# A change to a kernel

A Trainium2 kernel in raw Bass. Each change is traced through the code before it is run; then its result is given, and at the end why.

## The inputs

From the reference program:

~~~python
kernel_name = 'mk_macaron_d1_jaxref_r4_9f8d67'
~~~

The reference program's inputs, by name, type and shape:

~~~text
L0_attn_x: float32 [1, 4096, 256]
L0_attn_Wq: float32 [256, 256]
L0_attn_bq: float32 [256]
L0_attn_Wk: float32 [256, 256]
L0_attn_bk: float32 [256]
L0_attn_Wv: float32 [256, 256]
L0_attn_bv: float32 [256]
L0_attn_Wo: float32 [256, 256]
L0_attn_bo: float32 [256]
L0_ffn_router_weight: float32 [256, 8]
L0_ffn_gate_up_proj: float32 [8, 256, 512]
L0_ffn_gate_up_proj_bias: float32 [8, 512]
L0_ffn_down_proj: float32 [8, 256, 256]
L0_ffn_down_proj_bias: float32 [8, 256]
~~~

## The kernel

This version passes the check below. Parts that the changes do not touch are left out, as marked.

~~~python
from contextlib import ExitStack
import concourse.bass as bass
from concourse import mybir
ALU = mybir.AluOpType
ACT = mybir.ActivationFunctionType
AX = mybir.AxisListType
F32 = mybir.dt.float32
F32R = mybir.dt.float32r
BF16 = mybir.dt.bfloat16
I32 = mybir.dt.int32
U32 = mybir.dt.uint32
P = 128
T, H = 4096, 256
NT = T // P
NG = NT // 2
KC = H // P
E, I = 8, 256
# ... lines 18 to 23 left out
NP = NS // 2
FULL = T * TOPK // P + E - 1
RING = 4
QC = 8
QK = QC // 2
NQC = NQ // QC
# ... lines 30 to 37 left out
C_ID, C_UP, C_BLK = 0, P, 2 * P
C_COS = 3 * P
C_SIN = C_COS + NT
C_P = C_SIN + NT * ROT
# ... lines 42 to 48 stand in the diff
    return min(2, FULL - 2 * s) if isinstance(s, int) else 2
def wait(eng, sem, n):
    if not (isinstance(n, int) and n <= 0):
        eng.wait_ge(sem, n)
# ... lines 53 to 64 left out
class Steps:
    def __init__(self, eng, sem, passed):
        self.eng, self.sem, self.passed, self.n, self.done_in_body = eng, sem, passed, 0, 0
    def hold(self):
        self.eng.sem_inc(self.passed, 1)
    def mark(self, ins):
        self.n = self.n + 1
        self.done_in_body += 1
        ins.then_inc(self.sem, 1)
        return self.n
    def need(self, n):
        self.eng.wait_ge(self.sem, n)
    def done(self, ins):
        self.need(self.mark(ins))
# ... lines 79 to 98 left out
def build(nc, x, Wq, bq, Wk, bk, Wv, bv, Wo, bo, Wr, Wup, bup, Wdn, bdn, consts, out):
    ctx = ExitStack()
    def sb(name, shape, dt):
        return ctx.enter_context(nc.sbuf_tensor(name, shape, dt))
    def sem(name):
        return ctx.enter_context(nc.semaphore(name))
    def scratch(name, shape, dt=F32):
        return nc.dram_tensor(name, shape, dt).ap()
    with ctx:
        xn_dram = [scratch(f"xn_dram{n}", [T, H]) for n in range(2)]
        y_dram = [scratch(f"y_dram{n}", [T * TOPK, H]) for n in range(2)]
        q_dram = scratch("q_dram", [P, NT, H])
        xs = sb("xs", [P, NT, H], F32)
        up_w = [sb(f"up_{h}", [P, KC, E, F], F32R) for h in ("hi", "lo")]
# ... lines 113 to 118 stand in the diff
        up_bias = sb("up_bias", [1, 2, F], F32)
        xT = [sb(f"xT_{h}", [P, 2, 2, KC, P], F32R) for h in ("hi", "lo")]
        aT = [sb(f"aT_{h}", [P, 2, KC, P], F32R) for h in ("hi", "lo")]
        xn1 = [sb(f"xn1_{h}", [P, 2, 2, H], F32R) for h in ("hi", "lo")]
        cst = sb("cst", [P, NCONST], F32)
# ... lines 124 to 126 left out
        logit = sb("logit", [P, NT, E], F32)
# ... lines 128 to 136 left out
        small = sb("small", [P, 48], F32)
        bst = sb("bst", [P, 2, 2, 6], F32)
        sbmv = sb("sbmv", [P, 8], F32)
        work = sb("work", [P, WORK], F32)
        ps = ctx.enter_context(nc.psum_tensor("ps", [P, 8, 512], F32))
        ident = cst[:, C_ID:C_ID + P]
        def area(at, *shape, dt=F32):
            n = 1
            for d in shape:
                n *= d
            words = n // 2 if dt is BF16 else n
            assert at + words <= WORK
            v = work[:, at:at + words]
            if dt is not F32:
                v = v.bitcast(dt)
            names = "abcd"[:len(shape)]
            if len(shape) == 1:
                return v
            return v.rearrange(f"p ({' '.join(names)}) -> p {' '.join(names)}",
                               **dict(zip(names[1:], shape[1:])))
        raw = area(3136, 2, 1536)
        iotaS = area(2048, P, 2, dt=BF16)
# ... lines 159 to 165 stand in the diff
        upv = area(3080, 2, I)
        act_v = area(3592, 2, 2, I)
# ... lines 168 to 172 left out
        xn_a = area(2048, 4, 2, H)
        qk = area(4096, 2, 2, 2 * H)
# ... lines 175 to 181 stand in the diff
        iint = area(6208, 256, dt=I32)
        bstage = area(2304, NB)
        x_loaded = [sem(f"x_loaded{c}") for c in range(4)]
        consts_loaded = sem("consts_loaded")
        router_loaded = sem("router_loaded")
        out_w_loaded = sem("out_w_loaded")
        raw_loaded = [sem(f"raw_loaded{b}") for b in range(2)]
        raw_hi = sem("raw_hi")
        raw_lo = sem("raw_lo")
        folded = sem("folded")
        up_hi = sem("up_hi")
        qk_loaded, qk_folded, qk_hi, qk_lo = sem("qk_loaded"), sem("qk_folded"), sem("qk_hi"), sem("qk_lo")
        bias_in = sem("bias_in")
        bias_loaded = sem("bias_loaded")
        bias_split = sem("bias_split")
        bias_zeroed = sem("bias_zeroed")
        consts_made = sem("consts_made")
        iotas_made = sem("iotas_made")
        dve_step = sem("dve_step")
        pool_step = sem("pool_step")
        pool_passed = sem("pool_passed")
        dve_passed = sem("dve_passed")
        class Norm:
            def __init__(self, n):
                s = self.s = lambda name: sem(f"{name}{n}")
                self.var, self.sd, self.norm_in, self.xn = s("var"), s("sd"), s("norm_in"), s("xn")
                self.x_T, self.x_hi, self.x_lo = s("x_T"), s("x_hi"), s("x_lo")
        class Layer(Norm):
# ... lines 210 to 218 stand in the diff
                self.name_col, self.names_T, self.names = s("name_col"), s("names_T"), s("names")
                self.hot_used, self.routed = s("hot_used"), s("routed")
# ... lines 221 to 228 left out
        L = [Layer(0), Layer(1)]
        A = Norm(2)
        qk_ps, qk_sb, rot_parts, rot_done = sem("qk_ps"), sem("qk_sb"), sem("rot_parts"), sem("rot_done")
        xn_hi, xn_lo, rot_cos = sem("xn_hi"), sem("xn_lo"), sem("rot_cos")
# ... lines 233 to 246 stand in the diff
            h, j, w = ((0, 512, 800), (6208, 6720, 1376))[b]
            return (area(h, QK, P, 2, dt=BF16), area(j, QK, NS, 2, dt=BF16),
                    area(w, 2, QK, NS * 2, dt=BF16).rearrange("p v k (j r) -> p v k j r", r=2))
        @block.sync
        def _(sp):
            sp.dma_start(cst[:, :], consts).then_inc(consts_loaded, 16)
            def load_x(c):
                sp.dma_start(xs[:, 8 * c:8 * c + 8, :], x_v[:, 8 * c:8 * c + 8, :]).then_inc(x_loaded[c], 16)
            load_x(0)
            load_x(1)
            def load_raw(e, b):
                sp.dma_start(raw[:, b, 0:KC * F].rearrange("p (c f) -> p c f", c=KC),
                             Wup[bass.ds(e, 1)].rearrange("a (c p) f -> p (a c) f", p=P)).then_inc(raw_loaded[b], 16)
                sp.dma_start(first_row[:, b, :], Wup[bass.ds(e, 1), 0:1, :].rearrange("a r f -> (a r) f").to_broadcast(
                    [P, F])).then_inc(raw_loaded[b], 16)
                sp.dma_start(up_bias[:, b, :], bup[bass.ds(e, 1)]).then_inc(raw_loaded[b], 16)
# ... lines 263 to 272 left out
            for g in range(NG):
                sp.wait_ge(L[0].xn, g + 1)
                sp.dma_start(pair(xn_v[0], g)[:, :, 0:H - 1], xn_f[g % 4][:, :, 1:H]).then_inc(L[0].xn_stored[g % 4], 16)
                if g in LOADS_AT:
                    sp.wait_ge(raw_lo, LOADS_AT[g] - 1)
                    load_raw(LOADS_AT[g], LOADS_AT[g] % 2)
            for e in (6, 7):
                sp.wait_ge(raw_lo, e - 1)
                load_raw(e, e % 2)
            sp.wait_ge(L[0].routed, 1)
            for w, w_bias, c in ((Wq, bq, 0), (Wk, bk, H)):
                load_folded(qk_raw[:, :, c:c + H], w, w_bias, qk_loaded)
                sp.dma_start(first_row[:, 0, c:c + H], w[0:1, :].to_broadcast([P, H])).then_inc(qk_loaded, 16)
            sp.dma_start(first_row[:, 1, 0:H], Wv[0:1, :].to_broadcast([P, H])).then_inc(qk_loaded, 16)
            def wait_scattered(n):
                for k in range(RING):
                    sp.wait_ge(L[n].scattered[k], 16 * sum(halves(s) for s in range(k, NP, RING)))
            wait_scattered(0)
            for b in range(2):
# ... lines 292 to 298 stand in the diff
                    sp.wait_ge(L[0].y_used, g + 1)
                    sp.dma_start(ybuf[:, b], pair(y_v[0], g + 2)).then_inc(L[0].y_loaded[b], 16)
            for b in range(2):
                sp.wait_ge(q_stored[b], 16 * (NG // 2))
            sp.wait_ge(g_used, NG)
            for j in range(4):
                sp.dma_start(qin[:, j], pair(q_dram, j)).then_inc(q_loaded[j], 16)
            with sp.Fori(0, NG // 4 - 1) as it:
                for j in range(4):
                    g = it * 4 + j
                    sp.wait_ge(q_T, g + 1)
                    sp.dma_start(qin[:, j], pair(q_dram, g + 4)).then_inc(q_loaded[j], 16)
            wait_scattered(1)
            for j in range(4):
                sp.dma_start(ybuf[:, j], pair(y_v[1], j)).then_inc(L[1].y_loaded[j], 16)
            def finish(g, j, more):
                sp.wait_ge(L[1].y_used, g + 1)
                if more:
                    sp.dma_start(ybuf[:, j], pair(y_v[1], g + 4)).then_inc(L[1].y_loaded[j], 16)
                sp.dma_start(pair(out_v, g), pair(xs, g)).then_inc(out_stored, 16)
# ... lines 319 to 323 left out
            sp.wait_ge(out_stored, 16 * NG)
        @block.gpsimd
# ... lines 326 to 331 stand in the diff
                        (iotaS, P, [[1, P], [0, 2]], 0),
                        (iotaJ, NS, [[1, NS], [0, 2]], 0),
                        (numbers_v, NQ // 2, [[2, NQ // 2], [1, 2]], 1))):
                    st.done(nc.gpsimd.iota(iint[:, 0:n * 2], pattern=pattern, base=base, channel_multiplier=0))
                    st.done(nc.gpsimd.tensor_copy(dst[:, :, :], iint[:, 0:n * 2].rearrange("p (a b) -> p a b", b=2)))
            nc.gpsimd.memset(bstage, 0.0).then_inc(bias_zeroed, 1)
            make_iotas()
            pool.sem_inc(iotas_made, 1)
            def low(dst, src, hi):
                for a in range(KC):
                    for f in range(0, dst.shape[-1], H):
                        ins = nc.gpsimd.tensor_tensor(dst[:, a, f:f + H], src[:, a, f:f + H],
# ... lines 344 to 387 left out
            def first_pass(g, j, it):
                b = j % 2
                pool.wait_ge(xn_hi, g + 1)
                for u in range(2):
                    ins = nc.gpsimd.tensor_tensor(xn1[1][:, b, u, 0:H], xn_a[:, j, u],
                                                  xn1[0][:, b, u, 0:H].bitcast(F32), ALU.subtract)
                ins.then_inc(xn_lo, 1)
                if isinstance(g, int) and g >= NG - 2:
                    return
                v = qk[:, b].rearrange("p u (h j c) -> p u h j c", j=HD // 2, c=2)
                pool.wait_ge(rot_cos, g + 1)
                pool.wait_ge(rot_parts, g + 1)
                r, i = v[:, :, :, 0:ROT, 0], v[:, :, :, 0:ROT, 1]
                nc.gpsimd.tensor_tensor(r, r, rotr, ALU.subtract)
                nc.gpsimd.tensor_tensor(i, i, roti, ALU.add).then_inc(rot_done, 1)
                pool.wait_ge(k_hi, g + 1)
                for u in range(2):
                    ins = nc.gpsimd.tensor_tensor(aT[1][:, u].rearrange("p c k -> p (c k)"), qk[:, b, u, H:2 * H],
# ... lines 406 to 412 stand in the diff
            pool.sem_inc(iotas_made, 1)
            experts(1)
        @block.scalar
        def _(act):
            def bias_row(e, b):
# ... lines 418 to 421 left out
                nc.scalar.activation(into[:, :, 1], rows[:, :, 1], ACT.Copy, bias=1.0).then_inc(bias_in, 1)
            def high_up(e, b, c):
                act.wait_ge(bias_in, e + 1)
                nc.scalar.activation(up_w[0][:, c, e, :], raw[:, b, c * F:(c + 1) * F], ACT.Copy).then_inc(up_hi, 1)
            def high_down(e, b):
                nc.scalar.activation(dn_w[0][:, :, e, :], raw[:, b, KC * F:KC * (F + H)].rearrange("p (c f) -> p c f", c=KC),
# ... lines 428 to 434 stand in the diff
                act.wait_ge(l.norm_in, g + 1)
                for u in range(2):
                    ins = nc.scalar.activation(dst[:, u, first:H],
# ... lines 438 to 459 stand in the diff
            sqrt_var(L[0], 1, 1)
# ... lines 461 to 474 stand in the diff
                    e = WEIGHTS_AT[g]
                    bias_row(e, e % 2)
# ... lines 477 to 488 left out
            def gates(n):
                l = L[n]
                act.wait_ge(l.gap, 1)
                nc.scalar.activation(first_gate[:, :], small[:, 16:16 + NT], ACT.Sigmoid, scale=-1.0).then_inc(l.gated, 1)
                act.wait_ge(l.gated, 1)
                act.dma_start(xn_v[n][:, :, H - 1:H], first_gate[:, :, None],
                              allow_slow_non_contiguous=True).then_inc(l.gates_stored, 16)
# ... lines 496 to 512 left out
            def experts(l):
# ... lines 514 to 531 left out
                def y_out(s, k, rounds):
# ... lines 533 to 535 left out
                    for u in range(halves(s)):
                        ins = nc.scalar.activation(ysb[:, k, u, :], ps[:, 7, u * H:(u + 1) * H], ACT.Copy,
                                                   scale=slot_gate[:, k, u:u + 1])
# ... lines 539 to 583 left out
            def scale_cos(g, b):
                act.wait_ge(qk_sb, g + 1)
                for u in range(2):
                    w = qk[:, b, u, :].rearrange("p (h j c) -> p h j c", j=HD // 2, c=2)
                    ins = nc.scalar.activation(w[:, :, 0, :], w[:, :, 0, :], ACT.Copy,
                                               scale=cst[:, bass.ds(g * 2 + (C_COS + u), 1)])
# ... lines 590 to 592 left out
            def k_high(g, b):
                act.wait_ge(rot_done, g + 1)
                wait(act, g_used, g)
                nc.scalar.activation(aT[0].rearrange("p u c k -> p u (c k)"), qk[:, b, :, H:2 * H],
                                     ACT.Copy).then_inc(k_hi, 1)
            def first_pass(g, j, it):
                b, static = j % 2, isinstance(g, int)
                if not (static and g >= NG):
                    wait(act, xn_lo, g - 3)
                    normalise(A, xn_a[:, j], g, b, first=1)
                if not (static and g < 2):
                    xn_high(g - 2, (j + 2) % 4)
                    scale_cos(g - 2, b)
                if not (static and not 1 <= g <= NG):
                    qk_out(g - 1, 1 - b, it * 2 + (j - 1) // 2)
                if not (static and g >= NG):
                    xT_high(g, b)
                if not (static and g >= NG - 1):
                    sqrt_var(A, 1 - b, g + 1)
                if not (static and g < 2):
                    k_high(g - 2, b)
# ... lines 614 to 640 stand in the diff
        def _(pe):
            def transpose4(bank, src, n=2):
                for u in range(n):
                    for c in range(KC):
# ... lines 645 to 652 stand in the diff
                nc.tensor.matmul(out, st_hi, mv_lo, start=False, stop=False)
# ... lines 654 to 663 stand in the diff
                    for c in range(KC):
                        ins = nc.tensor.matmul(ps[:, 6 + b, u * E:(u + 1) * E], xTf[:, b, u, c, :],
                                               wr[:, c, :], start=(c == 0), stop=(c == KC - 1))
                ins.then_inc(l.logits, 1)
# ... lines 668 to 674 left out
            def route(l):
# ... lines 676 to 678 left out
                nc.tensor.matmul(ps[:, 2, NT * E:2 * NT * E], ones[:, :], m, start=True, stop=True).then_inc(l.prefix, 1)
                for c in range(NQC):
# ... lines 681 to 683 left out
                    for k in range(QC):
                        first, last = c == 0 and k == 0, c == NQC - 1 and k == QC - 1
# ... lines 686 to 694 left out
            def experts(l):
# ... lines 696 to 714 left out
                def a_transpose(s, b):
                    pe.wait_ge(l.act, s + 1)
                    wait(pe, l.a_lo, s)
                    transpose4(6, act_v[:, b], halves(s)).then_inc(l.a_T, 1)
                def down(s, b, e):
                    pe.wait_ge(l.a_lo, s + 1)
# ... lines 721 to 727 stand in the diff
                                          c == KC - 1)
                    ins.then_inc(l.y_ps, 1)
                def step(s, d, it):
                    b, last = (1 + d) % 2, isinstance(s, int) and s + 1 >= NP
# ... lines 732 to 762 left out
            def a_in(g, j):
                pe.wait_ge(A.xn, g + 1)
                transpose4(j % 2, xn_a[:, j]).then_inc(A.x_T, 1)
            def project(g, b):
                for u in range(2):
# ... lines 768 to 786 stand in the diff
            def first_pass(g, j, it):
                static = isinstance(g, int)
                if not (static and not 1 <= g <= NG):
                    project(g - 1, (j + 1) % 2)
# ... lines 791 to 829 stand in the diff
            q_transpose(2, 2, 0)
            attend(1, 1)
            l = L[1]
            def second_pass(g, j, it):
                b, static = j % 2, isinstance(g, int)
                if not (static and g + 3 >= NG):
# ... lines 836 to 846 stand in the diff
        def _(dve):
# ... lines 848 to 850 left out
            v.memset(ones[:, :], 1.0)
# ... lines 852 to 857 stand in the diff
                st.done(v.tensor_copy(select[:, :, :], rows[:, :, None].to_broadcast([P, E + 1, P])))
                st.done(v.tensor_scalar(not_first, cst[:, C_P:C_P + 1], 1.0, -1.0, ALU.min, ALU.mult))
            def split_biases():
                dve.wait_ge(bias_loaded, 16 * 6)
# ... lines 862 to 866 left out
                v.tensor_copy(biases[Q64:Q64 + 32, :], bstage[Q64:Q64 + 32]).then_inc(bias_split, 1)
            def fold(e, b, k):
                dve.wait_ge(raw_loaded[b], 64 * (k + 1))
                w = raw[:, b, 0:KC * F].rearrange("p (c f) -> p c f", c=KC)
                v.tensor_tensor(w, w, first_row[:, b, None, :].to_broadcast([P, KC, F]), ALU.subtract).then_inc(folded, 1)
# ... lines 872 to 875 left out
            mv = [[sbmv[:, 4 * b + 2 * u:4 * b + 2 * u + 2] for u in range(2)] for b in range(2)]
            def moment(b, c):
                return sbmv[:, 4 * b:4 * b + 4].rearrange("p (u c) -> p u c", c=2)[:, :, c]
            def moments(l, g, b):
# ... lines 880 to 884 left out
                for u in range(2):
                    ins = v.bn_aggr(mv[b][u], bst[:, b, u, :])
# ... lines 887 to 905 stand in the diff
            dve.wait_ge(x_loaded[0], 16)
            moments(l, 0, 0)
            moments(l, 1, 1)
            scale_and_shift(l, 0, 0)
# ... lines 910 to 920 left out
            def route(n):
                l = L[n]
                mask = area(0, NT * E, dt=BF16)
                lg = logit[:, :, :]
# ... lines 925 to 929 left out
                top = area(7040, 2, NT)
                pick = area(7104, NT)
                pos = area(7136, NT, TOPK)
                posi = area(7200, 2, NQ, dt=I32)
                posb = area(7328, 2, NQ, dt=BF16)
                tiles = area(7400, 2, 16)
# ... lines 936 to 942 stand in the diff
                    st.done(v.tensor_reduce(top[:, k, :], lg, AX.X, ALU.max))
                    st.done(v.tensor_tensor(eq, lg, top[:, k, :, None].to_broadcast([P, NT, E]), ALU.is_equal))
                    st.done(v.scalar_tensor_tensor(out=cand, in0=eq, scalar=-float(E), in1=eiota,
                                                   op0=ALU.mult, op1=ALU.add))
                    st.done(v.tensor_reduce(pick, cand, AX.X, ALU.min))
                    st.done(v.tensor_tensor(oh[k], cand, pick[:, :, None].to_broadcast([P, NT, E]), ALU.is_equal))
# ... lines 949 to 955 stand in the diff
                for k in range(2):
# ... lines 957 to 990 left out
                for ch in range(NQC):
# ... lines 992 to 1003 left out
                    v.tensor_tensor(values[:, 0], column(numbers[:, :], NS), ht, ALU.mult).then_inc(l.hot, 1)
# ... lines 1005 to 1017 left out
                st.done(v.tensor_scalar(sign[:, :], second[:, :], -1.0, 0.5, ALU.mult, ALU.add))
# ... lines 1019 to 1024 stand in the diff
                    n = halves(s)
                    for u in range(n):
                        v.scalar_tensor_tensor(out=slot_gate[:, k, u:u + 1], in0=xg[:, k, u, H:H + 1],
                                               scalar=sign[:, bass.ds(s * 2 + u, 1)],
                                               in1=second[:, bass.ds(s * 2 + u, 1)], op0=ALU.mult, op1=ALU.add)
                    v.tensor_tensor(xT[1][:, b, 0:n],
                                    ps[:, b, :].rearrange("p (u c t) -> p u c t", u=2, c=KC)[:, 0:n],
                                    xT[0][:, b, 0:n].bitcast(F32), ALU.subtract).then_inc(l.x_lo, 1)
                def a_lo(s, b):
                    dve.wait_ge(l.a_hi, s + 1)
                    n = halves(s)
                    v.tensor_tensor(aTb[b][1][:, 0:n],
                                    ps[:, 6, :].rearrange("p (u c t) -> p u c t", u=2, c=KC)[:, 0:n],
                                    aTb[b][0][:, 0:n].bitcast(F32), ALU.subtract).then_inc(l.a_lo, 1)
# ... lines 1039 to 1073 left out
            def combine(l, g, j, k, between=None):
                dve.wait_ge(l.y_loaded[j], 16 * (k + 1))
                def add(c):
                    return v.tensor_tensor(pair(xs, g), pair(xs, g), ybuf[:, j, :, c, :], ALU.add)
                first = st.mark(add(0))
# ... lines 1079 to 1096 left out
            def rotate_whole(g, b):
                dve.wait_ge(qk_sb, g + 1)
                dve.wait_ge(rot_done, g)
                dve.wait_ge(rot_cos, g + 1)
                w = ps[:, 2 + 2 * b:4 + 2 * b, :].rearrange("p u (h j c) -> p u h j c", j=HD // 2, c=2)
                sin = cst[:, bass.ds(g * 2 * ROT + C_SIN, 2 * ROT)].rearrange("p (u j) -> p u j", u=2)[
                    :, :, None, :].to_broadcast([P, 2, 2 * HEADS, ROT])
                v.tensor_tensor(rotr, w[:, :, :, 0:ROT, 1], sin, ALU.mult)
                st.done(v.tensor_tensor(roti, w[:, :, :, 0:ROT, 0], sin, ALU.mult))
                t = qk[:, b].rearrange("p u (h j c) -> p u h j c", j=HD // 2, c=2)
                r, i = t[:, :, :, 0:ROT, 0], t[:, :, :, 0:ROT, 1]
                v.tensor_tensor(r, r, rotr, ALU.subtract)
                v.tensor_tensor(i, i, roti, ALU.add).then_inc(rot_done, 1)
            def key_low(g, b):
                dve.wait_ge(k_hi, g + 1)
                v.tensor_tensor(aT[1].rearrange("p u c k -> p u (c k)"), qk[:, b, :, H:2 * H],
                                aT[0].rearrange("p u c k -> p u (c k)").bitcast(F32), ALU.subtract).then_inc(k_lo, 1)
            def first_pass(g, j, it):
                b, static = j % 2, isinstance(g, int)
                scale_and_shift(A, g, b)
                def turn():
                    if not (static and g < 2):
                        rotate(g - 2, b)
                if not (static and g == NG - 1):
                    combine(L[0], g + 1, 1 - b, it * 2 + (j + 1) // 2, turn)
                else:
                    turn()
                if not (static and g == NG - 1):
# ... lines 1125 to 1169 stand in the diff
                if not (static and g + 3 >= NG):
                    q_low(g + 3, 1 - b)
            add_out(0, 0)
            dve.wait_ge(x_done, 1)
# ... lines 1174 to 1215 left out
~~~

## The check

Each version is built for the chip and then run in the instruction-level simulator with its race detector on. The run must end, and the outputs must be finite and agree with the reference within bounds. A version can fail by a data race, a semaphore race, a deadlock, NaN or inf, wrong values, a read of memory that it has not written, or a refusal by the build. The simulator fills memory that was never written with NaN and refuses most reads of bytes that still belong to an earlier tile.

## Change 1, to the kernel above

~~~diff
--- before.py
+++ after.py
@@ -42,7 +42,7 @@
 C_EPS = C_P + 2
 C_E = C_EPS + 1
 NCONST = C_E + E
-NB = H
+NB = H + E
 Q32, Q64 = 32, 64
 WORK = 8192
 def halves(s):
@@ -113,6 +113,12 @@
         dn_w = [sb(f"dn_{h}", [P, KC, E, H], F32R) for h in ("hi", "lo")]
         qk_w = [sb(f"qk_{h}", [P, KC, 2 * H], F32R) for h in ("hi", "lo")]
         wr = sb("wr", [P, KC, E], F32)
+        wr_row = sb("wr_row", [P, E], F32)
+        wr_fold = sb("wr_fold", [P, KC, E], F32)
+        wr_mid = sb("wr_mid", [P, KC, E], F32)
+        wr_parts = sb("wr_parts", [P, KC, 2 * E], F32R)
+        sd_all = sb("sd_all", [P, NT], F32)
+        inv_all = sb("inv_all", [P, NT], F32)
         biases = sb("biases", [P, NB], BF16)
         select = sb("select", [P, E + 1, P], BF16)
         first_row = sb("first_row", [P, 2, F], F32)
@@ -159,7 +165,7 @@
         iotaJ = area(7744, NS, 2, dt=BF16)
         xn_f = [area(at, 2, H) for at in (0, 512, 6464, 7232)]
         qk_raw = area(7168, KC, 2 * H)
-        xn_r = area(0, 2, 2, H)
+        xn_r = [area(at, 2, H) for at in (5184, 5696, 2304, 0)]
         xTf = area(1024, 2, 2, KC, P)
         xg = area(0, RING, 2, H + 1)
         glu = area(2056, 2, 2, I)
@@ -175,7 +181,12 @@
         rotr = area(6144, 2, 2 * HEADS, ROT)
         roti = area(6464, 2, 2 * HEADS, ROT)
         wv = area(6784, KC, H)
-        wo = area(7296, KC, H)
+        wo = area(7296, KC, H + E)
+        share = area(7824, P)
+        bo_col = area(7952, KC)
+        no_weights = area(7956, P, dt=BF16)
+        woT = area(0, KC, H)
+        bo_wide = area(1028, KC, P)
         gT = area(516, KC, H)
         sT = area(1284, KC, P)
         qin = area(3136, 4, 2, H)
@@ -210,9 +221,10 @@
             def __init__(self, n):
                 super().__init__(n)
                 s = self.s
-                self.xn_stored = [s(f"xn_stored_{j}") for j in range(2 if n else 4)]
-                self.xn_T, self.xn_Tsb = s("xn_T"), s("xn_Tsb")
-                self.logits, self.logit_sb = s("logits"), s("logit_sb")
+                self.xn_stored = [s(f"xn_stored_{j}") for j in range(4)]
+                if n == 0:
+                    self.xn_T, self.xn_Tsb = s("xn_T"), s("xn_Tsb")
+                    self.logits, self.logit_sb = s("logits"), s("logit_sb")
                 self.mask, self.prefix, self.gap, self.gated = s("mask"), s("prefix"), s("gap"), s("gated")
                 self.gates_stored = s("gates_stored")
                 self.hot_tile, self.hot, self.hot_hi = s("hot_tile"), s("hot"), s("hot_hi")
@@ -233,14 +245,21 @@
         k_hi, k_lo, g_used = sem("k_hi"), sem("k_lo"), sem("g_used")
         q_stored = [sem("q_stored_a"), sem("q_stored_b")]
         q_loaded = [sem(f"q_loaded_{j}") for j in range(4)]
-        mid_pe, mid_dve, m_hi, m_lo = sem("mid_pe"), sem("mid_dve"), sem("m_hi"), sem("m_lo")
+        mid_pe, mid_dve, mid_act, m_lo = sem("mid_pe"), sem("mid_dve"), sem("mid_act"), sem("m_lo")
         q_T, q_hi, q_lo, o_ps, x_done = sem("q_T"), sem("q_hi"), sem("q_lo"), sem("o_ps"), sem("x_done")
+        pre_ps, pre_done = sem("pre_ps"), sem("pre_done")
         out_stored = sem("out_stored")
         block = ctx.enter_context(nc.Block())
         x_v = x.rearrange("b (p i) h -> p (b i) h", p=P)
         out_v = out.rearrange("b (p i) h -> p (b i) h", p=P)
         xn_v = [d.rearrange("(p i) h -> p i h", p=P) for d in xn_dram]
         y_v = [d.rearrange("(p i k) h -> p i k h", p=P, k=TOPK) for d in y_dram]
+        def spread(l, g, b):
+            return sd_all[:, bass.ds(g * 2, 2)] if l is A else small[:, 8 + 2 * b:10 + 2 * b]
+        def inverse_of(l, g, b, u=None):
+            if l is L[1]:
+                return inv_all[:, bass.ds(g * 2, 2)] if u is None else inv_all[:, bass.ds(g * 2 + u, 1)]
+            return small[:, 12 + 2 * b:14 + 2 * b] if u is None else small[:, 12 + 2 * b + u:13 + 2 * b + u]
         def pair(v, g):
             return v[:, bass.ds(g * 2, 2)]
         def hot(b):
@@ -292,7 +311,9 @@
                 sp.dma_start(ybuf[:, b], pair(y_v[0], b)).then_inc(L[0].y_loaded[b], 16)
             sp.wait_ge(qk_lo, 1)
             load_folded(wv, Wv, bv, out_w_loaded)
-            sp.dma_start(wo, Wo.rearrange("(c p) o -> p c o", p=P)).then_inc(out_w_loaded, 16)
+            sp.dma_start(wo[:, :, 0:H], Wo.rearrange("(c p) o -> p c o", p=P)).then_inc(out_w_loaded, 16)
+            sp.dma_start(bo_col[:, :, None], bo.rearrange("(c p a) -> p c a", p=P, a=1),
+                         allow_slow_non_contiguous=True).then_inc(out_w_loaded, 16)
             with sp.Fori(0, NG // 2 - 1) as it:
                 for b in range(2):
                     g = it * 2 + b
@@ -326,6 +347,7 @@
         def _(pool):
             st = Steps(pool, pool_step, pool_passed)
             pool.dma_start(wr[:, :, :], Wr.rearrange("(c p) e -> p c e", p=P)).then_inc(router_loaded, 16)
+            pool.dma_start(wr_row[:, :], Wr[0:1, :].to_broadcast([P, E])).then_inc(router_loaded, 16)
             numbers_v = numbers[:, :].rearrange("p (n k) -> p n k", k=2)
             def make_iotas():
                 for k, (dst, n, pattern, base) in enumerate((
@@ -406,7 +428,7 @@
                                                   aT[0][:, u].rearrange("p c k -> p (c k)").bitcast(F32), ALU.subtract)
                 ins.then_inc(k_lo, 1)
             stages(pool, first_pass)
-            pool.wait_ge(mid_dve, 3)
+            pool.wait_ge(mid_dve, 4)
             for b in range(2):
                 pool.wait_ge(q_stored[b], 16 * (NG // 2))
             make_iotas()
@@ -428,7 +450,7 @@
                                      ACT.Copy).then_inc(raw_hi, 1)
             def sqrt_var(l, b, g):
                 act.wait_ge(l.var, g + 1)
-                nc.scalar.activation(small[:, 8 + 2 * b:10 + 2 * b],
+                nc.scalar.activation(spread(l, g, b),
                                      sbmv[:, 4 * b:4 * b + 4].rearrange("p (u c) -> p u c", c=2)[:, :, 1],
                                      ACT.Sqrt, bias=cst[:, C_EPS:C_EPS + 1]).then_inc(l.sd, 1)
             def normalise(l, dst, g, b, first=0):
@@ -438,22 +460,18 @@
                                                xs[:, bass.ds(g * 2 + u, 1), first:H].rearrange("p a h -> p (a h)"),
                                                ACT.Identity,
                                                bias=small[:, 2 * b + u:1 + 2 * b + u],
-                                               scale=small[:, 12 + 2 * b + u:13 + 2 * b + u])
+                                               scale=inverse_of(l, g, b, u))
                 ins.then_inc(l.xn, 1)
-            def xn_out(l, n, g, b):
+            def xn_out(l, g, b):
                 act.wait_ge(l.xn_T, g + 1)
-                if n == 1:
-                    act.dma_start(pair(xn_v[n], g)[:, :, 0:H - 1], xn_r[:, b, :, 1:H]).then_inc(l.xn_stored[b], 16)
                 nc.scalar.activation(xTf[:, b], ps[:, b, :].rearrange("p (u c t) -> p u c t", u=2, c=KC),
                                      ACT.Copy).then_inc(l.xn_Tsb, 1)
             def logits_out(l, g, b):
                 act.wait_ge(l.logits, g + 1)
                 nc.scalar.activation(pair(logit, g), ps[:, 6 + b, 0:2 * E].rearrange("p (u e) -> p u e", u=2),
                                      ACT.Copy).then_inc(l.logit_sb, 1)
-            def norm_step(l, n, g, b, first=False):
-                if n == 1 and not (isinstance(g, int) and g == NG - 1):
-                    sqrt_var(l, 1 - b, g + 1)
-                xn_out(l, n, g, b)
+            def norm_step(l, g, b, first=False):
+                xn_out(l, g, b)
                 if not first:
                     logits_out(l, g - 1, 1 - b)
             sqrt_var(L[0], 0, 0)
@@ -461,14 +479,14 @@
             normalise(L[0], xn_f[0], 0, 0)
             act.wait_ge(bias_zeroed, 1)
             for q in (0, Q32, Q64):
-                act.dma_start(bstage[q:q + E, :], bdn).then_inc(bias_loaded, 16)
-                act.dma_start(bstage[q + E:q + E + 1, :], bo.rearrange("(a o) -> a o", a=1)).then_inc(bias_loaded, 16)
+                act.dma_start(bstage[q:q + E, 0:H], bdn).then_inc(bias_loaded, 16)
+                act.dma_start(bstage[q + E:q + E + 1, 0:H], bo.rearrange("(a o) -> a o", a=1)).then_inc(bias_loaded, 16)
             for g in range(NG):
                 if g + 1 < NG:
                     k = (g + 1) % 4
                     wait(act, L[0].xn_stored[k], 16 * ((g + 1) // 4))
                     normalise(L[0], xn_f[k], g + 1, k % 2)
-                norm_step(L[0], 0, g, g % 2, first=g == 0)
+                norm_step(L[0], g, g % 2, first=g == 0)
                 if g + 2 < NG:
                     sqrt_var(L[0], g % 2, g + 2)
                 if g in WEIGHTS_AT:
@@ -614,27 +632,32 @@
                     store_q(g - 2, b)
             sqrt_var(A, 0, 0)
             stages(act, first_pass)
-            for g in range(NG, NG + 2):
-                first_pass(g, g % 4, g // 4)
+            first_pass(NG, NG % 4, NG // 4)
+            act.wait_ge(mid_pe, 1)
+            nc.scalar.activation(woT, ps[:, 0, :].rearrange("p (c v) -> p c v", c=KC), ACT.Copy).then_inc(mid_act, 1)
+            first_pass(NG + 1, (NG + 1) % 4, (NG + 1) // 4)
             def q_high(g, b):
                 act.wait_ge(q_T, g + 1)
                 nc.scalar.activation(xT[0][:, b], ps[:, 2 + b, :].rearrange("p (u c t) -> p u c t", u=2, c=KC),
                                      ACT.Copy).then_inc(q_hi, 1)
             q_high(0, 0)
             q_high(1, 1)
-            act.wait_ge(mid_pe, 2)
-            nc.scalar.activation(qk_w[0][:, :, 0:H], ps[:, 4, :].rearrange("p (a o) -> p a o", a=KC),
-                                 ACT.Copy).then_inc(m_hi, 1)
+            act.wait_ge(mid_pe, 4)
+            nc.scalar.activation(qk_w[0][:, :, 0:NB], ps[:, 4:6, 0:NB], ACT.Copy).then_inc(mid_act, 1)
             q_high(2, 0)
             sqrt_var(L[1], 0, 0)
             def second_pass(g, j, it):
                 b = j % 2
                 static = isinstance(g, int)
+                wait(act, L[1].xn_stored[j], 16 * it)
+                normalise(L[1], xn_r[j], g, b)
                 if not (static and g + 3 >= NG):
                     q_high(g + 3, 1 - b)
-                norm_step(L[1], 1, g, b, first=static and g == 0)
+                act.wait_ge(L[1].xn, g + 1)
+                act.dma_start(pair(xn_v[1], g)[:, :, 0:H - 1], xn_r[j][:, :, 1:H]).then_inc(L[1].xn_stored[j], 16)
+                if not (static and g == NG - 1):
+                    sqrt_var(L[1], 1 - b, g + 1)
             stages(act, second_pass)
-            logits_out(L[1], NG - 1, 1)
             gates(1)
             experts(L[1])
         @block.tensor
@@ -645,8 +668,8 @@
                         k = (u * KC + c) * P
                         ins = nc.tensor.transpose(ps[:, bank, k:k + P], src[:, u, c * P:(c + 1) * P], ident)
                 return ins
-            def bias(out, e):
-                nc.tensor.matmul(out, select[:, bass.ds(e, 1), :].rearrange("p a m -> p (a m)"), biases[:, :],
+            def bias(out, e, n):
+                nc.tensor.matmul(out, select[:, bass.ds(e, 1), :].rearrange("p a m -> p (a m)"), biases[:, 0:n],
                                  start=True, stop=False)
             def product(out, st_hi, st_lo, mv_hi, mv_lo, stop, start=False):
                 nc.tensor.matmul(out, st_hi, mv_hi, start=start, stop=False)
@@ -654,10 +677,10 @@
                 return nc.tensor.matmul(out, st_lo, mv_hi, start=False, stop=stop)
             pe.wait_ge(consts_loaded, 16)
             pe.wait_ge(consts_made, 1)
-            pe.wait_ge(router_loaded, 16)
+            pe.wait_ge(router_loaded, 32)
             def xn_transpose(l, g, j):
                 pe.wait_ge(l.xn, g + 1)
-                transpose4(j % 2, xn_r[:, j % 2] if l is L[1] else xn_f[j]).then_inc(l.xn_T, 1)
+                transpose4(j % 2, xn_f[j]).then_inc(l.xn_T, 1)
             def logits(l, g, b):
                 pe.wait_ge(l.xn_Tsb, g + 1)
                 for u in range(2):
@@ -721,7 +744,7 @@
                     wait(pe, l.y_sb, s)
                     for u in range(halves(s)):
                         o = ps[:, 7, u * H:(u + 1) * H]
-                        bias(o, e[u])
+                        bias(o, e[u], H)
                         for c in range(KC):
                             ins = product(o, aTb[b][0][:, u, c, :], aTb[b][1][:, u, c, :],
                                           dn_w[0][:, c, bass.ds(e[u], 1), :], dn_w[1][:, c, bass.ds(e[u], 1), :],
@@ -768,19 +791,29 @@
                     o = ps[:, 2 + 2 * b + u, :]
                     if u == 0:
                         pe.wait_ge(A.x_lo, g + 1)
+                        wait(pe, pre_done, g)
                     for c in range(KC):
-                        ins = product(o, xT[0][:, b, u, c, :], xT[1][:, b, u, c, :], qk_w[0][:, c, :], qk_w[1][:, c, :],
-                                      c == KC - 1, start=c == 0)
-                    ins.then_inc(qk_ps, 1)
-            def key_sums(g, b, first=False, last=False):
+                        hi, lo = xT[0][:, b, u, c, :], xT[1][:, b, u, c, :]
+                        ins = product(o, hi, lo, qk_w[0][:, c, :], qk_w[1][:, c, :], c == KC - 1, start=c == 0)
+                        if c == KC - 1:
+                            ins.then_inc(qk_ps, 1)
+                        router = ps[:, 7, u * 2 * E:(u + 1) * 2 * E]
+                        nc.tensor.matmul(router, hi, wr_parts[:, c, :], start=c == 0, stop=False)
+                        ins = nc.tensor.matmul(router, lo, wr_parts[:, c, :], start=False, stop=c == KC - 1)
+                ins.then_inc(pre_ps, 1)
+            def clear_sums():
+                for c in range(KC):
+                    nc.tensor.matmul(ps[:, 6, c * H:(c + 1) * H], no_weights, biases[:, 0:H], start=True, stop=False,
+                                     skip_group_check=True)
+            def key_sums(g, b, last=False):
                 pe.wait_ge(xn_lo, g + 1)
                 pe.wait_ge(k_lo, g + 1)
                 for u in range(2):
                     k_u = [t[:, u].rearrange("p c k -> p (c k)") for t in aT]
                     for c in range(KC):
-                        o = ps[:, 6 + c, 0:H]
+                        o = ps[:, 6, c * H:(c + 1) * H]
                         hi, lo = [t[:, b, u, c * P:(c + 1) * P] for t in xn1]
-                        nc.tensor.matmul(o, hi, k_u[0], start=first and u == 0, stop=False, skip_group_check=True)
+                        nc.tensor.matmul(o, hi, k_u[0], start=False, stop=False, skip_group_check=True)
                         nc.tensor.matmul(o, hi, k_u[1], start=False, stop=False, skip_group_check=True)
                         ins = nc.tensor.matmul(o, lo, k_u[0], start=False, stop=last and u == 1, skip_group_check=True)
                 ins.then_inc(g_used, 1)
@@ -791,39 +824,59 @@
                 if not (static and g >= NG):
                     a_in(g, j)
                 if not (static and g < 3):
-                    key_sums(g - 3, (j + 1) % 2, first=static and g == 3, last=static and g == NG + 2)
+                    if static and g == 3:
+                        clear_sums()
+                    key_sums(g - 3, (j + 1) % 2, last=static and g == NG + 2)
             pe.wait_ge(qk_hi, 1)
             pe.wait_ge(qk_lo, 1)
             stages(pe, first_pass)
-            for g in range(NG, NG + 3):
-                first_pass(g, g % 4, g // 4)
+            first_pass(NG, NG % 4, NG // 4)
+            pe.wait_ge(out_w_loaded, 80)
+            for c in range(KC):
+                for a in range(KC):
+                    k = (c * KC + a) * P
+                    nc.tensor.transpose(ps[:, 0, k:k + P], wo[:, a, c * P:(c + 1) * P], ident)
+            for c in range(KC):
+                ins = nc.tensor.matmul(ps[:, 1, 0:E], share, wr_fold[:, c, :], start=c == 0, stop=c == KC - 1)
+            ins.then_inc(mid_pe, 1)
+            first_pass(NG + 1, (NG + 1) % 4, (NG + 1) // 4)
+            pe.wait_ge(mid_act, 1)
+            pe.wait_ge(mid_dve, 1)
+            for a in range(KC):
+                for c in range(KC):
+                    nc.tensor.matmul(ps[:, 1, (1 + a) * E:(2 + a) * E], woT[:, c, a * P:(a + 1) * P], wr_mid[:, c, :],
+                                     start=c == 0, stop=c == KC - 1)
+            for c in range(KC):
+                ins = nc.tensor.matmul(ps[:, 1, 3 * E:4 * E], bo_wide[:, c, :], wr_mid[:, c, :], start=c == 0,
+                                       stop=c == KC - 1)
+            ins.then_inc(mid_pe, 1)
+            first_pass(NG + 2, (NG + 2) % 4, (NG + 2) // 4)
             def q_transpose(g, j, k):
                 pe.wait_ge(q_loaded[j], 16 * (k + 1))
                 transpose4(2 + j % 2, qin[:, j]).then_inc(q_T, 1)
             q_transpose(0, 0, 0)
-            pe.wait_ge(out_w_loaded, 64)
-            pe.wait_ge(mid_dve, 1)
+            pe.wait_ge(mid_dve, 2)
             for a in range(KC):
                 for c in range(KC):
-                    ins = nc.tensor.matmul(ps[:, 5, a * P:(a + 1) * P], wv[:, c, a * P:(a + 1) * P],
+                    ins = nc.tensor.matmul(ps[:, 1, a * P:(a + 1) * P], wv[:, c, a * P:(a + 1) * P],
                                            gT[:, c, a * P:(a + 1) * P], start=(c == 0), stop=(c == KC - 1))
             ins.then_inc(mid_pe, 1)
             q_transpose(1, 1, 0)
-            pe.wait_ge(mid_dve, 2)
+            pe.wait_ge(mid_dve, 3)
             for a in range(KC):
-                ins = nc.tensor.matmul(ps[:, 4, a * H:(a + 1) * H], sT[:, a, :], wo[:, a, :], start=True, stop=True)
+                ins = nc.tensor.matmul(ps[:, 4 + a, 0:NB], sT[:, a, :], wo[:, a, :], start=True, stop=True)
             ins.then_inc(mid_pe, 1)
             def attend(g, b):
                 for u in range(2):
-                    o = ps[:, 4 + b, u * H:(u + 1) * H]
+                    o = ps[:, 4 + 2 * b + u, 0:NB]
                     if u == 0:
                         wait(pe, x_done, g - 1)
-                    bias(o, E)
+                    bias(o, E, NB)
                     if u == 0:
                         pe.wait_ge(q_lo, g + 1)
                     for a in range(KC):
-                        ins = product(o, xT[0][:, b, u, a, :], xT[1][:, b, u, a, :], qk_w[0][:, a, 0:H],
-                                      qk_w[1][:, a, 0:H], a == KC - 1)
+                        ins = product(o, xT[0][:, b, u, a, :], xT[1][:, b, u, a, :], qk_w[0][:, a, 0:NB],
+                                      qk_w[1][:, a, 0:NB], a == KC - 1)
                 ins.then_inc(o_ps, 1)
             pe.wait_ge(m_lo, 1)
             attend(0, 0)
@@ -836,11 +889,7 @@
                     q_transpose(g + 3, (j + 3) % 4, it + (j + 3) // 4)
                 if not (static and g + 2 >= NG):
                     attend(g + 2, b)
-                xn_transpose(l, g, b)
-                if not (static and g < 1):
-                    logits(l, g - 1, 1 - b)
             stages(pe, second_pass)
-            logits(l, NG - 1, 1)
             route(l)
             experts(l)
         @block.vector
@@ -852,6 +901,12 @@
             v.tensor_copy(upper[:, :], cst[:, C_UP:C_UP + P]).then_inc(consts_made, 1)
             rows = small[:, 16:17 + E]
             not_first = small[:, 4:5]
+            def split_router():
+                dve.wait_ge(router_loaded, 32)
+                st.done(v.tensor_tensor(wr_fold[:, :, :], wr[:, :, :], wr_row[:, None, :].to_broadcast([P, KC, E]),
+                                        ALU.subtract))
+                st.done(v.tensor_copy(wr_parts[:, :, 0:E], wr_fold[:, :, :]))
+                v.tensor_tensor(wr_parts[:, :, E:2 * E], wr_fold[:, :, :], wr_parts[:, :, 0:E].bitcast(F32), ALU.subtract)
             def make_select():
                 st.done(v.tensor_tensor(rows, ident[:, 0:E + 1], ident[:, Q32:Q32 + E + 1], ALU.add))
                 st.done(v.tensor_tensor(rows, rows, ident[:, Q64:Q64 + E + 1], ALU.add))
@@ -887,19 +942,12 @@
                 ins.then_inc(l.var, 1)
             def inverse(l, g, b):
                 dve.wait_ge(l.sd, g + 1)
-                return st.mark(v.reciprocal(small[:, 12 + 2 * b:14 + 2 * b], small[:, 8 + 2 * b:10 + 2 * b]))
-            def normalise(l, dst, g, b, inverted):
-                st.need(inverted)
-                for u in range(2):
-                    ins = v.tensor_scalar(dst[:, u, 0:H], xs[:, bass.ds(g * 2 + u, 1), :].rearrange("p a h -> p (a h)"),
-                                          mv[b][u][:, 0:1], small[:, 12 + 2 * b + u:13 + 2 * b + u],
-                                          ALU.subtract, ALU.mult)
-                ins.then_inc(l.xn, 1)
+                return st.mark(v.reciprocal(inverse_of(l, g, b), spread(l, g, b)))
             def scale_and_shift(l, g, b):
                 wait(dve, l.xn, g - 1)
                 st.need(inverse(l, g, b))
                 v.scalar_tensor_tensor(out=small[:, 2 * b:2 + 2 * b], in0=moment(b, 0), scalar=-1.0,
-                                       in1=small[:, 12 + 2 * b:14 + 2 * b], op0=ALU.mult,
+                                       in1=inverse_of(l, g, b), op0=ALU.mult,
                                        op1=ALU.mult).then_inc(l.norm_in, 1)
             make_select()
             l = L[0]
@@ -936,7 +984,8 @@
                 tilei = area(7440, 16, dt=I32)
                 nam = area(7460, 2, NS)
                 cmp = area(512, NS, E)
-                dve.wait_ge(l.logit_sb, NG)
+                if n == 0:
+                    dve.wait_ge(l.logit_sb, NG)
                 dve.wait_ge(iotas_made, n + 1)
                 eiota = cst[:, None, C_E:C_E + E].to_broadcast([P, NT, E])
                 for k in range(TOPK):
@@ -949,7 +998,12 @@
                     if k == 0:
                         st.done(v.scalar_tensor_tensor(out=lg, in0=oh[0], scalar=MASKED, in1=lg,
                                                        op0=ALU.mult, op1=ALU.add))
-                v.tensor_tensor(small[:, 16:16 + NT], top[:, 1, :], top[:, 0, :], ALU.subtract).then_inc(l.gap, 1)
+                gap = small[:, 16:16 + NT]
+                ins = v.tensor_tensor(gap, top[:, 1, :], top[:, 0, :], ALU.subtract)
+                if n == 1:
+                    st.done(ins)
+                    ins = v.tensor_tensor(gap, gap, inv_all[:, :], ALU.mult)
+                ins.then_inc(l.gap, 1)
                 for stored in l.xn_stored:
                     dve.wait_ge(stored, 16 * (NG // len(l.xn_stored)))
                 v.tensor_tensor(mask.rearrange("p (i e) -> p i e", e=E), oh[0], oh[1], ALU.add).then_inc(l.mask, 1)
@@ -1019,6 +1073,7 @@
                 st.done(v.tensor_scalar(second[:, :], second[:, :], 0.5, None, ALU.mult))
                 if n == 0:
                     split_biases()
+                    split_router()
             def experts(l):
                 def x_lo(s, b, k):
                     dve.wait_ge(l.x_hi, s + 1)
@@ -1125,45 +1180,63 @@
                     dve.wait_ge(L[0].y_used, g + 2)
                     moments(A, g + 1, 1 - b)
                 xT_low(g, b)
+                if not (static and g < 1):
+                    router_out(g - 1)
+            def router_out(g):
+                dve.wait_ge(pre_ps, g + 1)
+                parts = ps[:, 7, 0:4 * E].rearrange("p (u k e) -> p u e k", u=2, k=2)
+                v.tensor_reduce(pair(logit, g), parts, AX.X, ALU.add).then_inc(pre_done, 1)
             combine(L[0], 0, 0, 0)
             dve.wait_ge(L[0].y_used, 1)
             v.memset(xn_a[:, :, :, 0:1], 1.0)
+            v.memset(share, 1.0 / H)
+            v.memset(no_weights, 0.0)
             moments(A, 0, 0)
             st.stages(12, first_pass)
-            for g in (NG - 2, NG - 1):
-                rotate_whole(g, g % 2)
-                key_low(g, g % 2)
-            dve.wait_ge(out_w_loaded, 64)
+            router_out(NG - 1)
+            rotate_whole(NG - 2, 0)
+            dve.wait_ge(out_w_loaded, 80)
+            v.tensor_copy(bo_wide, bo_col[:, :, None].to_broadcast([P, KC, P]))
+            key_low(NG - 2, 0)
+            dve.wait_ge(mid_pe, 1)
+            v.tensor_tensor(wr_mid[:, :, :], wr_fold[:, :, :], ps[:, 1, None, 0:E].to_broadcast([P, KC, E]),
+                            ALU.subtract).then_inc(mid_dve, 1)
+            rotate_whole(NG - 1, 1)
+            key_low(NG - 1, 1)
             fold_rows(wv, first_row[:, 1, 0:H])
+            dve.wait_ge(mid_pe, 2)
+            v.tensor_copy(wo[:, :, H:NB], ps[:, 1, E:3 * E].rearrange("p (a e) -> p a e", a=KC))
+            lg = logit[:, :, :]
+            st.done(v.tensor_tensor(lg, lg, sd_all[:, :, None].to_broadcast([P, NT, E]), ALU.mult))
+            v.tensor_tensor(lg, lg, ps[:, 1, None, 3 * E:4 * E].to_broadcast([P, NT, E]), ALU.add)
             def q_low(g, b):
                 dve.wait_ge(q_hi, g + 1)
                 v.tensor_tensor(xT[1][:, b], ps[:, 2 + b, :].rearrange("p (u c t) -> p u c t", u=2, c=KC),
                                 xT[0][:, b].bitcast(F32), ALU.subtract).then_inc(q_lo, 1)
             dve.wait_ge(g_used, NG)
-            v.tensor_copy(gT, ps[:, 6:8, 0:H]).then_inc(mid_dve, 1)
-            dve.wait_ge(mid_pe, 1)
-            v.tensor_tensor(sT, ps[:, 5, 0:KC * P].rearrange("p (a k) -> p a k", a=KC),
+            v.tensor_copy(gT.rearrange("p c k -> p (c k)"), ps[:, 6, :]).then_inc(mid_dve, 1)
+            dve.wait_ge(mid_pe, 3)
+            v.tensor_tensor(sT, ps[:, 1, 0:KC * P].rearrange("p (a k) -> p a k", a=KC),
                             cst[:, None, C_BLK:C_BLK + P].to_broadcast([P, KC, P]), ALU.mult).then_inc(mid_dve, 1)
             q_low(0, 0)
             q_low(1, 1)
-            dve.wait_ge(m_hi, 1)
-            v.tensor_tensor(qk_w[1][:, :, 0:H], ps[:, 4, :].rearrange("p (a o) -> p a o", a=KC),
-                            qk_w[0][:, :, 0:H].bitcast(F32), ALU.subtract).then_inc(m_lo, 1)
+            dve.wait_ge(mid_act, 2)
+            v.tensor_tensor(qk_w[1][:, :, 0:NB], ps[:, 4:6, 0:NB],
+                            qk_w[0][:, :, 0:NB].bitcast(F32), ALU.subtract).then_inc(m_lo, 1)
             dve.wait_ge(m_lo, 1)
             v.engine_nop().then_inc(mid_dve, 1)
             l1 = L[1]
             def add_out(g, b):
                 dve.wait_ge(o_ps, g + 1)
                 xr = pair(xs, g)
-                v.tensor_tensor(xr, xr, ps[:, 4 + b, :].rearrange("p (u h) -> p u h", u=2), ALU.add).then_inc(x_done, 1)
+                v.tensor_tensor(xr, xr, ps[:, 4 + 2 * b:6 + 2 * b, 0:H], ALU.add)
+                v.tensor_tensor(pair(logit, g), pair(logit, g), ps[:, 4 + 2 * b:6 + 2 * b, H:NB],
+                                ALU.add).then_inc(x_done, 1)
             def second_pass(g, j, it):
                 b, static = j % 2, isinstance(g, int)
-                k = it * 2 + j // 2
-                inverted = inverse(l1, g, b)
+                scale_and_shift(l1, g, b)
                 if not (static and g + 1 >= NG):
                     add_out(g + 1, 1 - b)
-                wait(dve, l1.xn_stored[b], 16 * k)
-                normalise(l1, xn_r[:, b], g, b, inverted)
                 if not (static and g + 1 >= NG):
                     dve.wait_ge(x_done, g + 2)
                     moments(l1, g + 1, 1 - b)
~~~

### Trace

1. Hunks in order.
- NB becomes H+E = 264, which touches `biases` and `bstage`.
- New SBUF tensors: `wr_row`, `wr_fold`, `wr_mid`, `wr_parts`, `sd_all`, `inv_all`.
- `xn_r` becomes four work slots; `wo` widens; `share`, `bo_col`, `no_weights`, `woT` and `bo_wide` are new work areas.
- L[1] loses xn_T, xn_Tsb, logits and logit_sb, and gets four `xn_stored`. `mid_act`, `pre_ps` and `pre_done` are new semaphores; `spread` and `inverse_of` are helpers.
- Sync loads `wo[:, :, 0:H]` and `bo_col`. Pool loads `wr_row` and waits mid_dve 4.
- ACT writes `woT`, copies 264 columns of banks 4 and 5, and normalises layer 1.
- PE accumulates router columns in bank 7, key sums in bank 6, mid products in banks 0, 1, 4 and 5, and `attend` in banks 4 to 7.
- DVE adds `split_router`, `router_out`, the logit rescale and the logit add.

2. Is the algebra right? `wr_fold` subtracts row 0 of Wr, so its row 0 is zero and the 1.0 in column 0 of `xn_a` adds nothing. Normalised rows sum to zero, so the rest equals xn·Wr. Multiplying by `sd_all` gives (x−mean)·Wr. The attention term needs Wr minus its column mean: `share` holds 1/256, summed over both chunks, and `wr_mid` subtracts it. `wo[:, :, H:NB]` is Wo·wr_mid, and columns 3E:4E of bank 1 hold bo·wr_mid. The bias row has zeros in H:NB from the memset of `bstage`, so bo is not counted twice. The missing 1/sd is positive, so the selection holds, and `gap` is multiplied by `inv_all`. The values agree.

3. Are the work areas disjoint while live? `wo` is 7296..7824, `share` 7824..7952, `bo_col` 7952..7954, `no_weights` 7956..8020. `woT` is 0..512, `gT` 516..1028, `bo_wide` 1028..1284, `sT` 1284..1540. The `xn_r` slots are 5184..5696, 5696..6208, 2304..2816 and 0..512. `qin` ends at 5184, `iint` starts at 6208, and `iotaS` is 2048..2176. No live pair overlaps.

4. Does `xn_r` overwrite old readers? Slots 0 and 1 cover `qk` and the start of `rotr`, and slot 2 covers `xn_a`. Before second_pass(0), ACT passes `q_high`, which follows q_loaded; sync issued those loads after both q_stored and g_used 16. It also waits mid_pe 4, which follows mid_dve 3, after the rotations. Slot 3 covers `woT`, whose PE reads precede mid_pe 2. Reuse waits `xn_stored[j], 16 * it`: 0 at g=0, 16 at g=4, 48 at g=12. Route waits 16*(16/4) = 64 per slot. The eq, oh and cand areas of route stand in left-out lines.

5. `share` and `no_weights` lie inside `qk_raw` (7168..8192). Does anything order DVE's memsets after the Pool and ACT reads of `qk_raw`? Sync's load of `wo` has `sp.wait_ge(qk_lo, 1)`; DVE prints no such wait. DVE has waited y_loaded[0], which follows every layer 0 scatter. If Pool has waited for the qk split before it issues the last scatter, the chain is closed. Those lines are left out (344 to 387), so this stays a possible race that the printed lines do not decide.

6. Do PE's readers of the memsets have order? `clear_sums` runs in first_pass(3) after project(2), which waits x_lo 3 from a later DVE instruction. `wr_parts` is written in route(0), before any x_lo of A. PE reads `share` after x_lo 16. These are closed.

7. Do the has_written bits in bank 6 give right sums? `clear_sums` writes zeros to columns 0:256 with start, then to 256:512 with start. The second clears the first half's bits, since the PSUM page of the Trainium skill says the zero region is the whole bank. The first key product then overwrites in the left half and adds to zero in the right half. Both give the product, and later matmuls accumulate. In bank 7, u=1 starts only after u=0's group has stopped.

8. Banks 7, 0 and 1 under two engines. project(g) waits pre_done g: none at g=0, 7 at g=7, 15 at g=15; DVE reads after pre_ps g+1. PE writes `wo` transposes in bank 0 after x_lo 16, so ACT and DVE have finished with banks 0 and 1. DVE reads bank 1 columns 0:8 after mid_pe 1. PE rewrites that bank after mid_dve 1, and again after mid_dve 2, which follows the reads of columns 8:32. ACT's read of bank 0 ends at mid_act 1.

9. Banks 4 to 7 in the second pass. The M product fills banks 4 and 5 at 264 columns, inside 512. ACT reads, then DVE after mid_act 2, and attend(0) follows m_lo. attend(1) uses banks 6 and 7, whose DVE reads finished before mid_dve 2. attend(2) waits x_done 1, attend(15) waits x_done 14. x_done is on the second DVE add, so both reads are over.

10. Can the tail deadlock? PE runs first_pass(16), then mid_pe 1. ACT's first_pass(16) needs k_hi inputs from rotate_whole(14), which DVE issues before its mid_pe wait. ACT writes `woT`, then first_pass(17) gives rot_cos 16 for rotate_whole(15). PE's first_pass(17) needs k_lo 15, issued before DVE's mid_pe 1 wait. mid_pe 2 needs mid_act 1 and mid_dve 1, both already due. g_used 16 follows key_low(15), then mid_dve 2, mid_pe 3, mid_dve 3, mid_pe 4, mid_act 2, m_lo, mid_dve 4. Every raised count matches its new increments.

11. Can the second pass deadlock? DVE's scale_and_shift(0) gives norm_in 1. ACT normalises, q_high(3) takes q_T 4 from PE's second_pass(0), and the store follows. add_out(1) needs o_ps 2, issued before the loop. q_low(3) then needs q_hi 4, and moments(1) has already released sqrt 1. No cycle appears. The step marks per trip remain, since `inverse` still marks once.

12. Same-engine reads on DVE: router_out(15) and the rescale are separated by `st.done` in rotate_whole. The constant add and add_out(0) are separated by mid_dve 2 and the wait for mid_pe 3. route(1) follows the x_done 16 wait of second_pass(14). `inv_all` is covered by `st.need`.

13. Loads and legality. `router_loaded` has two DMAs and is waited at 32. The output loads go from 64 to 80 with one more DMA. GpSimd touches no PSUM here, and each DVE instruction has one PSUM tensor input. SBUF grows by about 560 bytes; the full total needs left-out tensors.

14. Nothing printed fails. The riskiest new access is the DVE memset of `share` and `no_weights` inside `qk_raw`. The wait on `y_loaded[0]` closes it if the hidden Pool code waits for the split before it issues the last scatter; a data race there is the first alternative, a space refusal the second. A pass is forecast.

Verdict before the run: it passes the check (chance of passing: 68 in 100).

### Result

The version failed with a data race.

~~~text
RaceCondition: Single-core race (core 0)
WRITE(work) without proper synchronization with prior op READ(work) which is Pool instruction #208, but this WRITE is only synchronized with Pool instructions through #63.
Prior Instruction I-937 :  PL TensorTensor out=[dt.float32r@qk_lo_set+512:[[1024, 128], [1, 256]]] in=[dt.float32@work_set+7680:[[8192, 128], [1, 256]], dt.float32@qk_hi_set+512:[[1024, 128], [1, 256]]] op=AluOpType.subtract 
Current Instruction I-7935 : DVE Memset out=[dt.float32@work_set+7824:[[8192, 128], [1, 128]]] mode=Const constant=998244352 
~~~

## Trying a fix

Step 5 found it: Pool's I-937 reads `qk_raw` from word 7680, and DVE's I-7935 fills `share` from 7824, synchronized with Pool only through #63. DVE must wait for `qk_lo` before both memsets; that also covers `no_weights`, which lies in the same area.

~~~diff
--- before.py
+++ after.py
@@ -1190,4 +1190,5 @@
             dve.wait_ge(L[0].y_used, 1)
             v.memset(xn_a[:, :, :, 0:1], 1.0)
+            dve.wait_ge(qk_lo, 1)
             v.memset(share, 1.0 / H)
             v.memset(no_weights, 0.0)
~~~

Sync's loads of `wv` and `wo` over the same area rest on `qk_lo` 1, so the same wait should order both memsets after the split. PE needs that count before its first pass too, and no later DVE line printed here feeds the split, so a deadlock is unlikely. The larger risk is a fault hidden behind this one, such as route's left-out work areas against the moved `xn_r` slots. A pass is more likely than not. Chance of passing: 77 in 100.

The patched version passed the check.

The run confirms the wait as the cure: one `dve.wait_ge(qk_lo, 1)` orders both memsets and keeps the whole change; the patched version was not run on a chip. The Pool lines that raise `qk_lo` are left out, so that its count of 1 follows the split's last read rests on the clean run. The feared clash in route's left-out areas did not show.

## Why change 1 failed

A wait orders a write only after what precedes the counted increment. Sync issues the first load behind `y_loaded[0]` before its own `qk_lo` wait, so that wait lends DVE no order through it. Before the change, the printed load of `wo` into this area came after that wait. On a chip (not run), the Trainium skill's architecture page calls unsynchronised concurrent access a real hazard: an early memset could put 1/256 or zero into the low weights' source.

The trace in hindsight. Step 5 found the pair and rightly left it open: "DVE has waited y_loaded[0], which follows every layer 0 scatter" would close the chain only if Pool had waited for the split before it issued the last scatter. The run shows that the waits DVE has passed do not close it.

The printed sync code gave a warning. The first `ybuf[:, b]` loads stand before `sp.wait_ge(qk_lo, 1)`, and sync takes that wait before it loads `wv` and `wo` over `qk_raw`. That suggests that `y_loaded` alone was not enough.

Step 3's "No live pair overlaps" is false: it compared the areas it lists with one another but left out `qk_raw`, 7168..8192, which holds both `share` and `no_weights`.

Step 14 ranked this race as the first alternative yet forecast a pass. Its second alternative, a space refusal, occurred in neither version: the failing one ran, and the patched version passed.

To carry over. When a change places a new buffer inside a shared work area, list every earlier user of those words and, for each one, on the writing engine itself too, find a wait or an explicit drain that the writing engine has passed and that follows, directly or through other waits, that user's last access. A wait on a DMA does not gain that order from a wait that its issuing engine takes only after issuing it.
